# A change to a kernel

A Trainium2 kernel in raw Bass. Each change is traced through the code before it is run; then its result is given, and at the end why.

## The inputs

The reference program's inputs, by name, type and shape:

~~~text
x: float32 [16, 512, 256]
adj: int32 [16, 512, 512]
L0_gnn_Wq: float32 [256, 256]
L0_gnn_Wk: float32 [256, 256]
L0_gnn_Wv: float32 [256, 256]
L0_gnn_Wg: float32 [256, 512]
L0_gnn_bg: float32 [256]
L0_ffn_router_w: float32 [256, 8]
L0_ffn_Wg: float32 [8, 256, 512]
L0_ffn_Wu: float32 [8, 256, 512]
L0_ffn_Wd: float32 [8, 512, 256]
L0_ffn_Sg: float32 [256, 512]
L0_ffn_Su: float32 [256, 512]
L0_ffn_Sd: float32 [512, 256]
~~~

## The kernel

This version passes the check below. Parts that the changes do not touch are left out, as marked.

~~~python
from contextlib import ExitStack
import concourse.bass as bass
from concourse import mybir
P = 128
F32 = mybir.dt.float32
F32R = mybir.dt.float32r
BF16 = mybir.dt.bfloat16
I32 = mybir.dt.int32
U32 = mybir.dt.uint32
ALU = mybir.AluOpType
ACT = mybir.ActivationFunctionType
AX_X = mybir.AxisListType.X
LN_EPS = 1e-5
# ... lines 14 to 26 stand in the diff
    NT = N // P
    NH = 8
    DK = D // NH
    KF = D // P
    HPT = P // DK
    SCALE = float(DK) ** -0.5
# ... lines 33 to 43 stand in the diff
            return ctx.enter_context(nc.sbuf_tensor(name, shape, dt))
        def sem(name):
            return sems.enter_context(nc.semaphore(name))
        banks = [ctx.enter_context(nc.psum_tensor(f"bank{i}", [P, 512], F32)) for i in range(8)]
        S = banks[0:2]
        T = banks[2:4]
        C = banks[4:6]
        G = banks[6:8]
        xn = sb("xn", [P, NT, D])
        xp = sb("xp", [P, NT, D])
        xnp = sb("xnp", [P, NT, D])
        adj_i = sb("adj_i", [P, 2, N], I32)
        bias_q = [sb(f"bias_q{s}", [P, NT, N], BF16) for s in range(2)]
        xt_h = [sb(f"xt_h{s}", [P, KF, N], F32R) for s in range(2)]
        xt_l = [sb(f"xt_l{s}", [P, KF, N], F32R) for s in range(2)]
        QH, QL, KH, KL = range(4)
# ... lines 60 to 71 stand in the diff
        diff = sb("diff", [P, NT, D])
        x1 = sb("x1", [P, NT, D])
        W0, W1, WE, WT = D, D + 1, D + 2, D + 3
        wqkv_h = sb("wqkv_h", [P, KF, 3 * D], F32R)
        wqkv_l = sb("wqkv_l", [P, KF, 3 * D], F32R)
# ... lines 77 to 98 left out
        rstd = sb("rstd", [P, NT])
        rstd2 = sb("rstd2", [P, NT])
# ... lines 101 to 114 left out
        s_set = sem("s_set")
# ... lines 116 to 123 left out
        g_full = sem("g_full")
        g_hi = sem("g_hi")
        g_free = sem("g_free")
        s_ref = [sem(f"s_ref{h}") for h in range(NH)]
        s_full = sem("s_full")
        s_done = sem("s_done")
        p_exp = sem("p_exp")
        t_full = sem("t_full")
        t_free = sem("t_free")
# ... lines 133 to 138 stand in the diff
        s_rstd2 = sem("s_rstd2")
        s_xn2 = sem("s_xn2")
        s_st = sem("s_st")
        s_rt = sem("s_rt")
        s_el = sem("s_el")
# ... lines 144 to 146 left out
        s_held_pe, s_held_dve, s_held_pool, s_held_sp = (sem(f"s_held_{e}") for e in ("pe", "dve", "pool", "sp"))
# ... lines 148 to 167 left out
        UNITS = {p: name for name, p in sorted(UNIT_AT.items(), key=lambda x: x[1])}
# ... lines 169 to 171 left out
        def has(b, name, att, pre, post):
            kind = name[0]
            return late(b) if kind == "R" else post if kind in "CZXL" else pre
        def late(b):
            return b >= 2 if isinstance(b, int) else True
        def unit(b, name):
            return (b + 1) * NU + ORDER.index(name)
        def bank(par, name):
            return G[(par * NU + ORDER.index(name)) % 2]
        def hi_index(b, name):
            return (b + 1) * len(HI) + HI.index(name)
        def iterations(eng, body):
# ... lines 184 to 187 left out
            with eng.Fori(1, (NB - 2) // 2) as i:
                body(i * 2 + 1, 0, True, True, True)
                body(i * 2 + 2, 1, True, True, True)
            body(NB - 1, 0, True, False, True)
            body(NB, 1, False, False, True)
        def behind(b, p, lag, att):
            if p >= lag:
# ... lines 195 to 200 stand in the diff
        def _(sp):
            sp.dma_start(xn[:, :, :], x_t[0]).then_inc(s_x, 16)
            sp.dma_start(z[:, 0:3, :].rearrange("p i d -> p (i d)").rearrange("p (k n) -> p k n", k=1),
                         wqkv[0:P, :].rearrange("(k p) n -> p k n", p=P)).then_inc(s_w, 16)
            sp.dma_start(diff[:, 0:3, :].rearrange("p i d -> p (i d)").rearrange("p (k n) -> p k n", k=1),
                         wqkv[P:2 * P, :].rearrange("(k p) n -> p k n", p=P)).then_inc(s_w, 16)
            sp.dma_start(x1[:, :, :], wgate.rearrange("(k p) n -> p k n", p=P)).then_inc(s_w, 16)
            sp.dma_start(rw[:, :, :], router_w.rearrange("(k p) e -> p k e", p=P)).then_inc(s_w, 16)
            sp.dma_start(bgt[:, :], bg.rearrange("(o d) -> o d", o=1).to_broadcast([P, D])).then_inc(s_w, 16)
            def body(b, par, att, pre, post):
                B = b + 1
                A = b - 1
                if pre:
                    if not isinstance(B, int) or B > 0:
                        sp.wait_ge(g_full, unit(b - 1, "P1") + 1)
                        sp.wait_ge(s_xnst, B * 16)
                        sp.dma_start(xn[:, :, :], x_t[bass.ds(B, 1)].rearrange("o p i d -> p (o i) d")
# ... lines 218 to 221 left out
                if post:
                    sp.wait_ge(s_d, A * 2)
                    sp.wait_ge(s_xnst, A * 16 + 16)
                    dyn = not isinstance(A, int)
                    sp.dma_start(xp[:, :, :], x_t[bass.ds(A, 1)].rearrange("o p i d -> p (o i) d")
                                 if dyn else x_t[A]).then_inc(s_xp, 16)
# ... lines 228 to 239 stand in the diff
                    for r in {6: [0, 1, 2, 3], 7: [4, 5, 6, 7]}.get(h, []):
# ... lines 241 to 247 stand in the diff
                        for rows, (a, c) in enumerate([(QH, KH), (QL, KH), (QH, KL)]):
                            sp.dma_start(f32(stack[DK * rows:DK * rows + DK, r, :, :]),
                                         f32(qk[DK * j:DK * j + DK, m, a:c + 1:c - a, :])).then_inc(s_ref[r], 16)
                    dyn = not isinstance(A, int)
                    if h == 6 and post:
                        sp.wait_ge(s_mix, A * 2 + 2)
                        sp.dma_start(x1_t[bass.ds(A, 1)].rearrange("o p i d -> p (o i) d")
                                     if dyn else x1_t[A], x1[:, :, :]).then_inc(s_st, 16)
                    if h == 7 and post:
                        sp.wait_ge(g_free, unit(b, "X1") + 1)
# ... lines 258 to 261 left out
            sp.wait_ge(s_st, NB * 32)
        @block.tensor
        def _(pe):
            pe.wait_ge(s_const, 9)
            def split(out, lh, ll, rh, rl, first, last):
                pe.matmul(out, lh, rh, start=first, stop=False)
                pe.matmul(out, lh, rl, start=False, stop=False)
                return pe.matmul(out, ll, rh, start=False, stop=last)
            def turn(out, src, kf):
                for i in range(NT):
                    last = pe.transpose(out[:, P * i:P * i + P], src[:, i, P * kf:P * kf + P], ident[:, :])
                return last
            def do_unit(b, par, name):
                B, A = b + 1, b - 1
                o = bank(par, name)
                k = int(name[1])
                s = par
                if not (isinstance(b, int) and b == -1 and ORDER.index(name) == 0):
                    pe.wait_ge(g_free, unit(b, name) - 1)
                if name[0] == "P":
                    pe.wait_ge(s_xn, B * NT + NT)
# ... lines 283 to 289 stand in the diff
                        last = split(o[:, :], wqkv_h[:, kf, c0:c0 + P], wqkv_l[:, kf, c0:c0 + P],
                                     xt_h[s][:, kf, :], xt_l[s][:, kf, :], kf == 0, kf == KF - 1)
                elif name[0] == "V":
                    for ii in range(2):
                        i = 2 * k + ii
                        for kf in range(KF):
                            last = split(o[:, D * ii:D * ii + D], xt_h[s][:, kf, P * i:P * i + P],
# ... lines 297 to 304 stand in the diff
                    pe.matmul(o[:, 0:D], ones2[0:2, :], bg2[0:2, :], start=True, stop=False)
                    for kf in range(KF):
                        split(o[:, 0:D], xt_h[s][:, kf, tok], xt_l[s][:, kf, tok],
                              wg_h[:, KF + kf, :], wg_l[:, KF + kf, :], False, False)
                    for kf in range(KF):
                        last = split(o[:, 0:D], ct_h[:, kf, tok], ct_l[:, kf, tok],
                                     wg_h[:, kf, :], wg_l[:, kf, :], False, kf == KF - 1)
                elif name[0] == "X":
                    pe.wait_ge(s_xn2, A * NT + NT)
                    last = turn(o, xn2, k)
                elif name[0] == "L":
                    pe.wait_ge(g_free, unit(b, "X1") + 1)
                    zt = z[:, :, :].rearrange("p i d -> p (i d)")
                    for i in range(NT):
                        for kf in range(KF):
                            last = pe.matmul(o[:, E * i:E * i + E], zt[:, N * kf + P * i:N * kf + P * i + P],
                                             rw[:, kf, :], start=kf == 0, stop=kf == KF - 1)
                elif name[0] == "R":
                    pe.wait_ge(s_rt, (b - 2) * RT + RT_MB)
                    for i in range(NT):
# ... lines 325 to 327 left out
                        last = pe.matmul(o[:, E * i:E * i + E], ones_b[:, :], msum[:, :], start=False, stop=True)
                last.then_inc(g_full, 1)
            def body(b, par, att, pre, post):
                here = 1 - par
                for h in range(NH):
                    for t in range(NT):
# ... lines 334 to 344 stand in the diff
                            n = eb * POS + ep
                            pe.wait_ge(p_exp, n + 1)
                            if not isinstance(eb, int) or eb > 0 or ep >= 2:
                                pe.wait_ge(t_free, n - 1)
                            for kt in range(NT):
                                last = pe.transpose(T[ep % 2][:, P * kt:P * kt + P],
                                                    pf[ep % RING][:, P * kt:P * kt + P], ident[:, :])
                            last.then_inc(t_full, 1)
                        if p in UNITS:
                            name = UNITS[p]
                            if has(b, name, att, pre, post):
                                do_unit(b, par, name)
                            else:
# ... lines 358 to 375 stand in the diff
        def _(act):
            act.wait_ge(s_w, 80)
            zf = z[:, :, :].rearrange("p i d -> p (i d)")
            df = diff[:, :, :].rearrange("p i d -> p (i d)")
            act.activation(wqkv_h[:, 0, :], zf[:, 0:3 * D], ACT.Copy).then_inc(s_set, 1)
            act.activation(wqkv_h[:, 1, :], df[:, 0:3 * D], ACT.Copy).then_inc(s_set, 1)
            act.activation(wg_h[:, :, :], x1[:, :, :], ACT.Copy).then_inc(s_set, 1)
            def evacuate(b, par, name):
                B, A = b + 1, b - 1
                o = bank(par, name)
                k = int(name[1])
                act.wait_ge(g_full, unit(b, name) + 1)
                if name[0] in "VZXL":
                    act.wait_ge(g_free, unit(b, name))
                if name[0] == "P":
                    act.activation(xt_h[par][:, k, :], o[:, :], ACT.Copy).then_inc(g_hi, 1)
                elif name[0] in "QK":
                    if name == "Q0":
                        for h in range(NH):
                            act.wait_ge(s_ref[h], B * 48)
# ... lines 396 to 403 stand in the diff
                    act.activation(z[:, k, :], o[:, 0:D], ACT.Tanh, scale=0.5).then_inc(g_free, 1)
                elif name[0] == "C":
                    act.activation(ct_h[:, k, :], o[:, :], ACT.Copy).then_inc(g_hi, 1)
                elif name[0] == "X":
                    act.wait_ge(s_mix, A * 2 + 1)
                    act.activation(zf[:, N * k:N * k + N], o[:, :], ACT.Copy).then_inc(g_free, 1)
                elif name[0] == "L":
                    act.wait_ge(s_rt, A * RT)
                    act.activation(lg[:, :, :], o[:, 0:NT * E].rearrange("p (i e) -> p i e", e=E),
                                   ACT.Copy).then_inc(g_free, 1)
            def second_choice(A):
                act.wait_ge(s_rt, A * RT + RT_DL)
                act.activation(el[:, :], dl[:, :], ACT.Exp).then_inc(s_el, 1)
            def att_before(b):
                return not isinstance(b, int) or b >= 1
            def body(b, par, att, pre, post):
                A = b - 1
                for h in range(NH):
                    for t in range(NT):
                        p = h * NT + t
                        if p - 1 in UNITS:
# ... lines 425 to 427 left out
                            elif has(b, name, att, pre, post):
                                evacuate(b, par, name)
                            else:
                                act.wait_ge(g_full, unit(b, name) + 1)
                                if name in HI:
                                    act.wait_ge(g_hi, hi_index(b, name))
                                else:
                                    act.wait_ge(g_free, unit(b, name))
                                act.nop().then_inc(g_hi if name in HI else g_free, 1)
                        eb, ep, was = behind(b, p, EVAC, att)
# ... lines 438 to 453 stand in the diff
            second_choice(NB - 1)
        @block.vector
        def _(dve):
            zf = z[:, :, :].rearrange("p i d -> p (i d)")
# ... lines 458 to 466 stand in the diff
                dve.tensor_copy(iota_e[:, :], iota_i[:, :]).then_inc(s_rt0, 1)
# ... lines 468 to 474 stand in the diff
                dve.tensor_tensor(bg2[:, :], bgt[:, :], f32(bgh[:, :]), ALU.subtract).then_inc(s_lo, 1)
                dve.wait_ge(s_lo, 4)
                dve.tensor_copy(bg2[0:1, :], bgh[0:1, :]).then_inc(s_lo, 1)
                dve.wait_ge(s_lo, 5)
                dve.wait_ge(s_rt0, 4)
                dve.nop().then_inc(s_set, 2)
            def low(b, par, name):
                B, A = b + 1, b - 1
                o = bank(par, name)
# ... lines 484 to 486 left out
                else:
                    dve.wait_ge(g_full, unit(b, name) + 1)
                dve.wait_ge(g_free, unit(b, name))
                if name[0] == "P":
                    dve.tensor_tensor(xt_l[par][:, k, :], o[:, :], f32(xt_h[par][:, k, :]), ALU.subtract).then_inc(g_free, 1)
                elif name[0] in "QK":
                    hi, lo = (QH, QL) if name[0] == "Q" else (KH, KL)
                    dve.tensor_tensor(qk[:, k, lo, :], o[:, :], f32(qk[:, k, hi, :]), ALU.subtract).then_inc(g_free, 1)
                elif name[0] == "C":
                    dve.tensor_tensor(ct_l[:, k, :], o[:, :], f32(ct_h[:, k, :]), ALU.subtract).then_inc(g_free, 1)
                elif name[0] == "R":
                    dve.tensor_tensor(posb[:, :, :], o[:, 0:NT * E].rearrange("p (i e) -> p i e", e=E),
                                      start_e[:, :].rearrange("p (o e) -> p o e", o=1).to_broadcast([P, NT, E]),
                                      ALU.add).then_inc(g_free, 1)
            def skip(b, name):
                if name in HI:
                    dve.wait_ge(g_hi, hi_index(b, name) + 1)
                else:
                    dve.wait_ge(g_full, unit(b, name) + 1)
                dve.wait_ge(g_free, unit(b, name))
                dve.nop().then_inc(g_free, 1)
# ... lines 508 to 510 left out
                    dve.bn_stats(st[:, i, :], src[:, i, :]).then_inc(s, 1)
            def variance(st, m, va, s, base):
                dve.wait_ge(s, base + NT)
                dve.nop().then_inc(s_held_dve, 1)
                for i in range(NT):
# ... lines 516 to 536 stand in the diff
                    dve.max(mx8[:, i, :], lg[:, i, :]).then_inc(s_rt, 1)
                dve.wait_ge(s_rt, rt + RT_MAX)
                dve.nop().then_inc(s_held_dve, 1)
                for i in range(NT):
                    dve.max_index(ix8[:, i, :], mx8[:, i, :], lg[:, i, :]).then_inc(s_rt, 1)
                dve.wait_ge(s_rt, rt + RT_IX)
                dve.tensor_copy(ef[:, :, :], ix8[:, :, 0:2]).then_inc(s_rt, 1)
            def mark(A):
# ... lines 545 to 547 left out
                dve.tensor_tensor(oh, ef[:, :, :].rearrange("p i (k o) -> p (i k) o", o=1)
                                  .to_broadcast([P, 2 * NT, E]),
                                  iota_e[:, :].rearrange("p (o e) -> p o e", o=1)
                                  .to_broadcast([P, 2 * NT, E]), ALU.is_equal).then_inc(s_rt, 1)
# ... lines 552 to 558 left out
            def weigh(A):
                rt = A * RT
                wv = xn2[:, :, W0:W1 + 1]
# ... lines 562 to 565 left out
                dve.reciprocal(wv[:, :, 0], ea[:, :]).then_inc(s_rt, 1)
                dve.wait_ge(s_rt, rt + RT_W0)
                dve.tensor_copy(xn2[:, :, WE], ef[:, :, 0]).then_inc(s_rt, 1)
                dve.tensor_scalar(xn2[:, :, WT], xn2[:, :, WT], float(N), None, ALU.add).then_inc(s_rt, 1)
                dve.tensor_tensor(wv[:, :, 1], el[:, :], wv[:, :, 0], ALU.mult).then_inc(s_rt, 1)
            def place(b, par):
                rt = (b - 2) * RT
                dve.wait_ge(g_full, unit(b, "R0") + 1)
                low(b, par, "R0")
                dve.tensor_tensor(msum[:, :], msum[:, :], msd[:, :], ALU.add).then_inc(s_rt, 1)
                dve.wait_ge(g_free, unit(b, "R0") + 1)
                oh = onehot[:, :, :].rearrange("p (i k) e -> p i k e", k=2)
                dve.tensor_tensor(pick[:, :, :, :], oh, posb[:, :, :].rearrange("p i (o e) -> p i o e", o=1)
                                  .to_broadcast([P, NT, 2, E]), ALU.mult).then_inc(s_rt, 1)
# ... lines 580 to 585 left out
            def body(b, par, att, pre, post):
                B, A = b + 1, b - 1
                for h in range(NH):
                    for t in range(NT):
                        p = h * NT + t
# ... lines 591 to 603 stand in the diff
                            name = UNITS[p - 2]
                            if name[0] in "PQKC" and has(b, name, att, pre, post):
# ... lines 606 to 614 stand in the diff
                        if pre and p == DVE_AT["var"]:
                            dve.wait_ge(s_xn, B * NT)
                            variance(stats, mv, vr, s_stat, B * (2 * NT + 1))
                        if isinstance(b, int) and b == -1 and p == UNIT_AT["P1"] + 2:
                            prepare()
                        if pre and p in (DVE_AT["bias0"], DVE_AT["bias1"]):
                            k = 0 if p == DVE_AT["bias0"] else 1
                            dve.wait_ge(s_adj, B * 32 + 16 * k + 16)
                            if not isinstance(b, int) or b >= 1:
                                dve.wait_ge(s_done, b * POS)
                            dve.tensor_scalar(bias_q[par][:, 2 * k:2 * k + 2, :], adj_i[:, :, :], 0.0, MASKED,
                                              ALU.is_equal, ALU.mult).then_inc(s_bias, 1)
                        if post and p == DVE_AT["gate"]:
                            dve.wait_ge(g_free, unit(b, "Z3") + 1)
                            dve.wait_ge(s_d, A * 2 + 2)
                            dve.scalar_tensor_tensor(out=df[:, :], in0=zf[:, :], scalar=1.0, in1=df[:, :],
                                                     op0=ALU.add, op1=ALU.mult).then_inc(s_mix, 1)
                        if post and p == DVE_AT["x1"]:
                            dve.wait_ge(s_mix, A * 2 + 1)
                            x1f = x1[:, :, :].rearrange("p i d -> p (i d)")
                            dve.scalar_tensor_tensor(out=x1f, in0=df[:, :], scalar=0.5, in1=x1f,
                                                     op0=ALU.mult, op1=ALU.add).then_inc(s_mix, 1)
                        if post and p == DVE_AT["stat2"]:
                            dve.wait_ge(s_mix, A * 2 + 2)
                            statistics(x1, stats2, s_stat2, A * (2 * NT + 1))
# ... lines 640 to 647 stand in the diff
                            weigh(b - 2)
# ... lines 649 to 654 stand in the diff
        @block.gpsimd
        def _(pool):
            for m in (ident, ident_b):
                pool.memset(m[:, :], 0.0).then_inc(s_const, 1)
            pool.memset(below[:, :], 1.0).then_inc(s_const, 1)
# ... lines 660 to 662 left out
            for m in (ident, ident_b):
# ... lines 664 to 670 left out
            def scatter(A, j):
                if j == 0:
                    pool.wait_ge(s_rt, A * RT + RT_IDX)
                    pool.nop().then_inc(s_held_pool, 1)
                i, k = j // 2, j % 2
                pool.indirect_dma_start(
                    out=xg_dram, out_offset=bass.IndirectOffsetOnAxis(ap=idx[:, i, k:k + 1], axis=0),
                    in_=xn2[:, i, :], in_offset=None).then_inc(s_scat, 16)
            def body(b, par, att, pre, post):
                B, A = b + 1, b - 1
                for p in range(POS):
                    if p in SCATTER_AT and (b >= 2 if isinstance(b, int) else True):
                        scatter(b - 2, SCATTER_AT[p])
                    if pre and p == POOL_AT["rstd"]:
                        pool.wait_ge(s_stat, B * (2 * NT + 1) + 2 * NT + 1)
                        pool.wait_ge(s_xn, B * NT)
                        pool.tensor_tensor(rstd[:, :], vr[:, :], mhalf[:, :], ALU.pow).then_inc(s_rstd, 1)
                    if pre and p == POOL_AT["xn"]:
                        pool.wait_ge(s_rstd, B + 1)
                        pool.nop().then_inc(s_held_pool, 1)
                        for i in range(NT):
# ... lines 692 to 707 stand in the diff
                        pool.tensor_tensor(rstd2[:, :], vr2[:, :], mhalf[:, :], ALU.pow).then_inc(s_rstd2, 1)
                    if post and p == POOL_AT["xn2"]:
                        pool.wait_ge(s_rstd2, A + 1)
                        pool.wait_ge(s_scat, A * 16 * 2 * NT)
                        pool.nop().then_inc(s_held_pool, 1)
                        for i in range(NT):
                            pool.tensor_scalar(xn2[:, i, 0:D], x1[:, i, :], mv2[:, i, 0:1], rstd2[:, i:i + 1],
                                               ALU.subtract, ALU.mult).then_inc(s_xn2, 1)
            iterations(pool, body)
def ffn_phase(nc, sems, w_dram, xt2_dram, x1_dram, xg_dram, out, ident, msum, xn2, idx, s_scat, nb, region,
              experts, inter):
    D = out.shape[1]
# ... lines 720 to 722 left out
    NT = BLOCK // P
# ... lines 724 to 735 left out
    with ctx:
        def sb(name, shape, dt=F32):
            return ctx.enter_context(nc.sbuf_tensor(name, shape, dt))
        def sem(name):
            return sems.enter_context(nc.semaphore(name))
        banks = [ctx.enter_context(nc.psum_tensor(f"fbank{i}", [P, 512], F32)) for i in range(8)]
        GB, UB, TB, OB = banks[0:2], banks[2:4], banks[4:6], banks[6:8]
# ... lines 743 to 806 left out
        g_full = sem("g_fullb")
# ... lines 808 to 814 left out
        s_held_dve, s_held_pool, s_held_sp = (sem(f"f_held_{e}") for e in ("dve", "pool", "sp"))
# ... lines 816 to 840 left out
        def _(pool):
# ... lines 842 to 853 left out
            for j in range(2 * NT):
                pool.indirect_dma_start(
                    out=xg_dram, out_offset=bass.IndirectOffsetOnAxis(ap=idx[:, j // 2, j % 2:j % 2 + 1], axis=0),
                    in_=xn2[:, j // 2, :], in_offset=None).then_inc(s_scat, 16)
# ... lines 858 to 863 left out
            def add(n, s, first):
# ... lines 865 to 872 left out
                pool.nop().then_inc(s_held_pool, 1)
# ... lines 874 to 887 left out
        def _(sp):
# ... lines 889 to 914 left out
            def body(n, s, shared, before, after):
# ... lines 916 to 925 left out
                if after is not None:
# ... lines 927 to 930 left out
                    sp.nop().then_inc(s_held_sp, 1)
                    if after:
                        load_shared(n + 1, 1 - s)
                    else:
# ... lines 935 to 938 left out
                        if not before:
                            sp.wait_ge(s_tk, (n - SH) * TK)
                            sp.nop().then_inc(s_held_sp, 1)
# ... lines 942 to 958 left out
        def _(pe):
            def turn(n, s):
                pe.wait_ge(s_xb[s], (n - s) * 8 + 16)
                for k in range(KF):
                    if not isinstance(n, int) or n > SH:
                        pe.wait_ge(x_lo, n * 2 + k - 1)
                    for i in range(NT):
                        last = pe.transpose(TB[k][:, P * i:P * i + P], xb[s][:, i, P * k:P * k + P], ident[:, :])
                    last.then_inc(x_full, 1)
            def split(out_, lh, ll, rh, rl, first, last):
                pe.matmul(out_, lh, rh, start=first, stop=False)
                pe.matmul(out_, lh, rl, start=False, stop=False)
                return pe.matmul(out_, ll, rh, start=False, stop=last)
            def gate_up(n, s, m, shared):
# ... lines 973 to 976 left out
                for w, (bank, free, full) in enumerate([(GB, s_sg, g_full), (UB, s_am, u_full)]):
# ... lines 978 to 981 left out
                    for k in range(KF):
                        c = CH * w + inter * k + P * m
                        last = split(bank[m % 2][:, :], wh[ws][:, c:c + P], wl[ws][:, c:c + P],
                                     xh[s][:, k, :], xl[s][:, k, :], k == 0, k == KF - 1)
                    last.then_inc(full, 1)
            def down(n, s, shared):
# ... lines 988 to 990 left out
                for j in range(2):
# ... lines 992 to 995 left out
                    for ii in range(2):
                        i = 2 * j + ii
                        for m in range(MT):
                            c = 2 * CH + D * m
                            last = split(OB[j][:, D * ii:D * ii + D], ah[s][:, m, P * i:P * i + P],
                                         al[s][:, m, P * i:P * i + P], wh[ws][:, c:c + D], wl[ws][:, c:c + D],
                                         m == 0, m == MT - 1)
                    last.then_inc(y_full, 1)
            pe.wait_ge(s_ones, 1)
            pe.matmul(OB[0][:, 0:experts], fones[:, :], msum[:, :], start=True, stop=True).then_inc(s_cnt, 1)
            def body(n, s, shared, before, after):
                gate_up(n, s, 0, shared)
                gate_up(n, s, 1, shared)
                if after is False:
                    turn(n + 1, 1 - s)
# ... lines 1011 to 1017 left out
        def _(act):
            def high(n, s, shared):
# ... lines 1020 to 1023 left out
                for k in range(KF):
                    if not shared:
                        act.wait_ge(x_full, (n - SH) * 2 + k + 1)
                    act.activation(xh[s][:, k, :], flat(s)[:, BLOCK * k:BLOCK * k + BLOCK] if shared else TB[k][:, :],
                                   ACT.Copy).then_inc(x_hi, 1)
            def out_(n, s, first):
# ... lines 1030 to 1034 left out
                for j in range(2):
                    act.wait_ge(y_full, n * 2 + j + 1)
                    for ii in range(2):
                        i = 2 * j + ii
                        last = act.activation(yb[s][:, i, :], OB[j][:, D * ii:D * ii + D], ACT.Copy,
                                              scale=wt[s][:, i:i + 1])
                    last.then_inc(s_y[j], 1)
            def silu(n, s, m):
                k0 = n * MT + m
                act.wait_ge(g_full, k0 + 1)
# ... lines 1045 to 1048 left out
                act.activation(ah[s][:, m, :], am[m % 2][:, :], ACT.Copy).then_inc(s_ah, 1)
# ... lines 1050 to 1062 left out
        def _(dve):
# ... lines 1064 to 1068 left out
            def over(a, shape, pattern):
                return a.rearrange(pattern, o=1).to_broadcast(shape)
# ... lines 1071 to 1086 left out
            def mul(n, s, m):
# ... lines 1088 to 1092 left out
                dve.tensor_tensor(am[m % 2][:, :], sg[m % 2][:, :], UB[m % 2][:, :], ALU.mult).then_inc(s_am, 1)
# ... lines 1094 to 1103 left out
            def take(n, s):
# ... lines 1105 to 1111 left out
                dve.nop().then_inc(s_held_dve, 1)
# ... lines 1113 to 1116 left out
                dve.scalar_tensor_tensor(out=wa[:, :], in0=xb[s][:, :, WE], scalar=own[:, 0:1], in1=xb[s][:, :, W0],
                                         op0=ALU.is_equal, op1=ALU.mult).then_inc(s_tk, 1)
                dve.scalar_tensor_tensor(out=wb[:, :], in0=xb[s][:, :, WE], scalar=own[:, 0:1], in1=xb[s][:, :, W1],
                                         op0=ALU.not_equal, op1=ALU.mult).then_inc(s_tk, 1)
                dve.wait_ge(s_tk, t0 + 4)
                dve.tensor_tensor(wt[s][:, :], wa[:, :], wb[:, :], ALU.add).then_inc(s_tk, 1)
            def count_blocks():
# ... lines 1124 to 1132 left out
                dve.tensor_scalar(est[:, :], ef[:, :], float(region), None, ALU.mult).then_inc(s_k, 1)
                dve.tensor_scalar(jr[:, :], jf[:, :], float(BLOCK), None, ALU.mult).then_inc(s_k, 1)
# ... lines 1135 to 1140 left out
                chain(dve.tensor_tensor_scan(cum[:, :], ones_e[:, :], nblk[:, :], 0.0, ALU.mult, ALU.add))
                chain(dve.tensor_tensor(base[:, :], cum[:, :], nblk[:, :], ALU.subtract))
                chain(dve.scalar_tensor_tensor(out=shift[:, :], in0=base[:, :], scalar=float(BLOCK), in1=est[:, :],
                                               op0=ALU.mult, op1=ALU.subtract))
# ... lines 1145 to 1154 left out
            def tables():
                dve.tensor_tensor(tstart[:, :], cnt[:, :], est[:, :], ALU.add).then_inc(s_k, 1)
                dve.tensor_scalar(trf[:, :], ge1[:, :, experts - 1], float(UNUSED), None, ALU.mult).then_inc(s_k, 1)
                chain(dve.tensor_tensor(rows[:, :, :], rows[:, :, :], ge0[:, :, :], ALU.mult))
                dve.tensor_tensor(ge1[:, :, :], ge0[:, :, :], over(ef[:, :], [P, NR, experts], "p (o e) -> p o e"),
                                  ALU.mult).then_inc(s_k, 1)
# ... lines 1161 to 1201 left out
def program(nc, x, adj, wqkv, wgate, bg, router_w, w_all, out):
# ... lines 1203 to 1212 left out
    with ExitStack() as ctx:
        def sb(name, shape, dt=F32):
            return ctx.enter_context(nc.sbuf_tensor(name, shape, dt))
        ident = sb("ident", [P, P])
        msum = sb("msum", [P, experts], BF16)
        xn2 = sb("xn2", [P, n // P, XW])
        idx = sb("idx", [P, n // P, 2], U32)
        s_scat = ctx.enter_context(nc.semaphore("s_scat"))
        attention_phase(nc, ctx, x, adj, wqkv, wgate, bg, router_w, xn_dram, x1_dram, xt2_dram, xg_dram,
                        ident, msum, xn2, idx, s_scat, region)
        ffn_phase(nc, ctx, w_all, xt2_dram, x1_dram, xg_dram, out, ident, msum, xn2, idx, s_scat, nb, region,
                  experts, inter)
def kernel(x, adj, L0_gnn_Wq, L0_gnn_Wk, L0_gnn_Wv, L0_gnn_Wg, L0_gnn_bg, L0_ffn_router_w,
# ... lines 1226 to 1233 left out
    arrays = {
        "x": np.asarray(x),
        "adj": np.asarray(adj),
        "wqkv": np.concatenate([np.asarray(w).T for w in (L0_gnn_Wq, L0_gnn_Wk, L0_gnn_Wv)], axis=1),
        "wgate": np.asarray(L0_gnn_Wg).T,
# ... lines 1239 to 1254 left out
~~~

## The check

Each version is built for the chip and then run in the instruction-level simulator with its race detector on. The run must end, and the outputs must be finite and agree with the reference within bounds. A version can fail by a data race, a semaphore race, a deadlock, NaN or inf, wrong values, a read of memory that it has not written, or a refusal by the build. The simulator fills memory that was never written with NaN and refuses most reads of bytes that still belong to an earlier tile.

## Change 1, to the kernel above

~~~diff
--- before.py
+++ after.py
@@ -14,13 +14,13 @@
 MASKED = -1e30
 BLOCK = 512
 XW = 256 + 4
-UNIT_AT = {"R0": 1, "C0": 6, "C1": 7, "Z0": 10, "Z1": 11, "Z2": 12, "Z3": 13, "P0": 14, "P1": 15, "Q0": 18,
-           "K0": 19, "Q1": 20, "K1": 21, "V0": 22, "V1": 23, "X0": 24, "X1": 25, "L0": 28}
-ACT_AT = {"exp": 0}
-DVE_AT = {"mark": 0, "weigh": 2, "place": 3, "stat": 4, "var": 5, "bias0": 8, "gate": 15, "x1": 16,
-          "stat2": 17, "var2": 18, "bias1": 20, "choose": 30}
-POOL_AT = {"rstd": 6, "xn": 7, "diff": 9, "x1": 11, "rstd2": 19, "xn2": 20}
-SCATTER_AT = {3: 0, 4: 1, 5: 2, 10: 3, 12: 4, 13: 5, 14: 6, 15: 7}
+UNIT_AT = {"R0": 4, "C0": 9, "C1": 10, "Z0": 13, "Z1": 14, "Z2": 15, "Z3": 16, "P0": 17, "P1": 18, "Q0": 20,
+           "K0": 21, "Q1": 22, "K1": 23, "V0": 24, "V1": 25, "X0": 27, "X1": 28, "L0": 30}
+ACT_AT = {"exp": 3}
+DVE_AT = {"choose": 1, "mark": 2, "weigh": 4, "place": 6, "stat": 9, "var": 10, "bias0": 12, "gate": 18, "x1": 19,
+          "stat2": 20, "var2": 21, "bias1": 26}
+POOL_AT = {"rstd": 11, "xn": 12, "diff": 9, "x1": 14, "rstd2": 22, "xn2": 23}
+SCATTER_AT = {7: 0, 8: 1, 15: 2, 16: 3, 17: 4, 18: 5, 19: 6, 20: 7}
 def attention_phase(nc, sems, x, adj, wqkv, wgate, bg, router_w, xn_dram, x1_dram, xt2_dram, xg_dram,
                     ident, msum, xn2, idx, s_scat, region):
     NB, N, D = x.shape
@@ -33,11 +33,13 @@
     E = router_w.shape[1]
     TURN = 2
     EVAC = 2
-    PV = 4
-    NORM = 2 * NT
+    PV = 10
+    BACK = 22
     RING = 4
+    GRP = 4
+    TB_ = 2 * GRP
+    HALF = 2 * P
     POS = NH * NT
-    VW = DK + 2
     ctx = ExitStack()
     with ctx:
         def sb(name, shape, dt=F32):
@@ -60,12 +62,14 @@
         qk = sb("qk", [P, KF, 4, N], F32R)
         stack = sb("stack", [P, NH, 2, N], F32R)
         SR = 3 * DK
-        v = [sb(f"v{s}", [P, NT, NH, VW]) for s in range(2)]
+        v = [sb(f"v{s}", [P, NT, NH, DK]) for s in range(2)]
         pf = [sb(f"pf{i}", [P, N]) for i in range(RING)]
-        pt = [sb(f"pt{i}", [P, NT, P]) for i in range(RING)]
+        pt = [sb(f"pt{i}", [P, GRP, NT, HALF]) for i in range(2)]
+        ct = [sb(f"ct{i}", [P, N]) for i in range(2)]
         nmax = sb("nmax", [P, RING])
-        rden = sb("rden", [P, NH, NT])
-        c_tok = [sb(f"c_tok{s}", [P, NT, D]) for s in range(2)]
+        den = sb("den", [P, 2, NT, GRP])
+        rden = sb("rden", [P, 2, NT, GRP])
+        c_tok = sb("c_tok", [P, NT, D])
         ct_h = sb("ct_h", [P, KF, N], F32R)
         ct_l = sb("ct_l", [P, KF, N], F32R)
         z = sb("z", [P, NT, D])
@@ -133,6 +137,8 @@
         pv = sem("pv")
         s_norm = sem("s_norm")
         s_den = sem("s_den")
+        s_ct = sem("s_ct")
+        b_full = sem("b_full")
         s_d = sem("s_d")
         s_mix = sem("s_mix")
         s_stat2 = sem("s_stat2")
@@ -195,6 +201,8 @@
                 return b, p - lag, att
             before = att if not isinstance(b, int) else 0 < b <= NB
             return b - 1, p - lag + POS, before
+        def tile_of(p):
+            return p // 16, p // 8 % 2, p % GRP, 2 * (p // 8 % 2) + p % 8 // GRP
         def f32(t):
             return t.bitcast(F32)
         @block.sync
@@ -228,12 +236,12 @@
                     sp.dma_start(xnp[:, :, :], xn_t[bass.ds(A, 1)].rearrange("o p i d -> p (o i) d")
                                  if dyn else xn_t[A]).then_inc(s_xp, 16)
                 for h in range(NH):
-                    if h == 2 and pre:
+                    if h == 4 and pre:
                         sp.wait_ge(s_xn, B * NT + NT)
                         sp.dma_start(xn_t[B] if isinstance(B, int) else
                                      xn_t[bass.ds(B, 1)].rearrange("o p i d -> p (o i) d"),
                                      xn[:, :, :]).then_inc(s_xnst, 16)
-                    if h == 3 and pre:
+                    if h == 4 and pre:
                         sp.wait_ge(s_bias, B * 2 + 1)
                         sp.dma_start(adj_i[:, :, :], (adj_t[B] if isinstance(B, int) else
                                      adj_t[bass.ds(B, 1)].rearrange("o p i n -> p (o i) n"))[:, 2:4]).then_inc(s_adj, 16)
@@ -241,7 +249,7 @@
                         if not pre:
                             continue
                         if att:
-                            sp.wait_ge(s_full, b * POS + r * NT + NT)
+                            sp.wait_ge(s_full, b * POS + 16 * (r // GRP) + 12 + r % GRP + 1)
                             sp.nop().then_inc(s_held_sp, 1)
                         m, j = r // HPT, r % HPT
                         sp.wait_ge(g_free, unit(b, "K0" if m == 0 else "K1") + 1)
@@ -283,7 +291,7 @@
                     last = turn(o, xn, k)
                 elif name[0] in "QK":
                     if isinstance(b, int) and b == -1:
-                        pe.wait_ge(s_set, 15)
+                        pe.wait_ge(s_set, 7)
                     pe.wait_ge(g_free, unit(b, "P1") + 1)
                     c0 = (D if name[0] == "K" else 0) + P * k
                     for kf in range(KF):
@@ -297,8 +305,8 @@
                                          xt_l[s][:, kf, P * i:P * i + P], wqkv_h[:, kf, 2 * D:],
                                          wqkv_l[:, kf, 2 * D:], kf == 0, kf == KF - 1)
                 elif name[0] == "C":
-                    pe.wait_ge(s_norm, A * NH + NH)
-                    last = turn(o, c_tok[s], k)
+                    pe.wait_ge(s_norm, A * 2 + 2)
+                    last = turn(o, c_tok, k)
                 elif name[0] == "Z":
                     pe.wait_ge(g_free, unit(b, "C1") + 1)
                     tok = slice(P * k, P * k + P)
@@ -334,11 +342,13 @@
                         p = h * NT + t
                         if att:
                             n = b * POS + p
-                            if t == 0:
-                                pe.wait_ge(s_ref[h], b * 48 + 48)
+                            g, r, j, tq = tile_of(p)
+                            hd = GRP * g + j
+                            if tq == 0:
+                                pe.wait_ge(s_ref[hd], b * 48 + 48)
                             if not isinstance(b, int) or b > 0 or p >= 2:
                                 pe.wait_ge(s_done, n - 1)
-                            pe.matmul(S[p % 2][:, :], stack[0:SR, h, 0, P * t:P * t + P], stack[0:SR, h, 1, :],
+                            pe.matmul(S[p % 2][:, :], stack[0:SR, hd, 0, P * tq:P * tq + P], stack[0:SR, hd, 1, :],
                                       start=True, stop=True).then_inc(s_full, 1)
                         eb, ep, was = behind(b, p, TURN, att)
                         if was:
@@ -358,18 +368,28 @@
                                 pe.wait_ge(g_full, unit(b, name))
                                 pe.nop().then_inc(g_full, 1)
                         eb, ep, was = behind(b, p, PV, att)
-                        if was:
-                            eh, et = ep // NT, ep % NT
+                        if was and ep % TB_ < NT:
+                            g, r, kt = ep // 16, ep // TB_ % 2, ep % TB_
                             vs = v[here if ep <= p else par]
-                            if ep == 0:
-                                pe.wait_ge(g_free, unit(eb - 1, "V1") + 1)
-                            if et == 0 and not (isinstance(eb, int) and eb == 0 and eh < 2):
-                                pe.wait_ge(s_norm, eb * NH + eh - 1)
-                            pe.wait_ge(t_free, eb * POS + ep + 1)
-                            for kt in range(NT):
-                                last = pe.matmul(C[eh % 2][:, VW * et:VW * et + DK + 1], pt[ep % RING][:, kt, :],
-                                                 vs[:, kt, eh, 0:DK + 1], start=kt == 0, stop=kt == NT - 1)
-                            last.then_inc(pv, 1)
+                            if kt == 0:
+                                if ep == 0:
+                                    pe.wait_ge(g_free, unit(eb - 1, "V1") + 1)
+                                if r == 0 and (not isinstance(eb, int) or eb > 0):
+                                    pe.wait_ge(s_norm, eb * 2 + g - 1)
+                                pe.wait_ge(t_free, eb * POS + ep + TB_)
+                            for j in range(GRP):
+                                last = pe.matmul(C[g][DK * j:DK * j + DK, HALF * r:HALF * r + HALF],
+                                                 vs[:, kt, GRP * g + j, :], pt[r][:, j, kt, :],
+                                                 start=kt == 0, stop=kt == NT - 1)
+                            if kt == NT - 1:
+                                last.then_inc(pv, 1)
+                        eb, ep, was = behind(b, p, BACK + 1, att)
+                        if was and ep % 16 == 0:
+                            g = ep // 16
+                            pe.wait_ge(s_ct, eb * 2 + g + 1)
+                            for i in range(NT):
+                                last = pe.transpose(C[g][:, P * i:P * i + P], ct[g][:, P * i:P * i + P], ident[:, :])
+                            last.then_inc(b_full, 1)
             iterations(pe, body)
             do_unit(NB + 1, NB % 2, "R0")
         @block.scalar
@@ -396,8 +416,8 @@
                     act.activation(qk[:, k, QH if name[0] == "Q" else KH, :], o[:, :], ACT.Copy).then_inc(g_hi, 1)
                 elif name[0] == "V":
                     if att_before(b):
-                        act.wait_ge(pv, b * POS)
-                    act.activation(v[par][:, 2 * k:2 * k + 2, :, 0:DK].rearrange("p i h d -> p (i h) d"),
+                        act.wait_ge(pv, b * 4)
+                    act.activation(v[par][:, 2 * k:2 * k + 2, :, :].rearrange("p i h d -> p (i h) d"),
                                    o[:, :].rearrange("p (j d) -> p j d", d=DK), ACT.Copy).then_inc(g_free, 1)
                 elif name[0] == "Z":
                     act.wait_ge(s_st, A * 32)
@@ -438,16 +458,28 @@
                         if was:
                             n = eb * POS + ep
                             act.wait_ge(t_full, n + 1)
-                            if not isinstance(eb, int) or eb > 0 or ep >= RING:
-                                act.wait_ge(pv, n + 1 - RING)
-                            act.activation(pt[ep % RING][:, :, :], T[ep % 2][:, :].rearrange("p (k q) -> p k q", q=P),
+                            if ep % TB_ == 0 and (not isinstance(eb, int) or eb > 0 or ep >= 16):
+                                act.wait_ge(pv, eb * 4 + ep // TB_ - 1)
+                            g, r, j, tq = tile_of(ep)
+                            act.activation(pt[r][:, j, :, P * (tq % 2):P * (tq % 2) + P],
+                                           T[ep % 2][:, :].rearrange("p (k q) -> p k q", q=P),
                                            ACT.Copy).then_inc(t_free, 1)
                         if att:
                             n = b * POS + p
-                            r = p % RING
+                            i = p % RING
+                            g, r, j, tq = tile_of(p)
+                            if p % 16 == 0 and (not isinstance(b, int) or b > 0):
+                                act.wait_ge(s_norm, b * 2 + g - 1)
                             act.wait_ge(s_done, n + 1)
-                            act.activation(pf[r][:, :], pf[r][:, :], ACT.Exp, bias=nmax[:, r:r + 1],
-                                           scale=-1.0).then_inc(p_exp, 1)
+                            act.activation(pf[i][:, :], pf[i][:, :], ACT.Exp, bias=nmax[:, i:i + 1], scale=-1.0,
+                                           accum_out=den[:, g, tq, j:j + 1]).then_inc(p_exp, 1)
+                        eb, ep, was = behind(b, p, BACK, att)
+                        if was and ep % 16 == 0:
+                            g = ep // 16
+                            act.wait_ge(pv, eb * 4 + 2 * g + 2)
+                            if not isinstance(eb, int) or eb > 0:
+                                act.wait_ge(b_full, eb * 2 + g - 1)
+                            act.activation(ct[g][:, :], C[g][:, :], ACT.Copy).then_inc(s_ct, 1)
                         if p == ACT_AT["exp"] and late(b):
                             second_choice(b - 2)
             iterations(act, body)
@@ -458,9 +490,6 @@
             df = diff[:, :, :].rearrange("p i d -> p (i d)")
             dve.memset(f32(ones2[:, :]), 1.0).then_inc(s_set, 1)
             def prepare():
-                for s in range(2):
-                    for i in range(NT):
-                        dve.memset(v[s][:, i, :, DK:DK + 2], 1.0).then_inc(s_set, 1)
                 dve.memset(msum[:, :], 0.0).then_inc(s_rt0, 1)
                 dve.wait_ge(s_const, 9)
                 dve.tensor_scalar(xn2[:, :, WT], tok_i[:, :], -float(N), None, ALU.add).then_inc(s_rt0, 1)
@@ -468,7 +497,7 @@
                 dve.wait_ge(s_rt0, 3)
                 dve.tensor_scalar(start_e[:, :], iota_e[:, :], float(region), None, ALU.mult).then_inc(s_rt0, 1)
                 dve.tensor_copy(bgh[:, :], bgt[:, :]).then_inc(s_set, 1)
-                dve.wait_ge(s_set, 13)
+                dve.wait_ge(s_set, 5)
                 dve.tensor_tensor(wqkv_l[:, 0, :], zf[:, 0:3 * D], f32(wqkv_h[:, 0, :]), ALU.subtract).then_inc(s_lo, 1)
                 dve.tensor_tensor(wqkv_l[:, 1, :], df[:, 0:3 * D], f32(wqkv_h[:, 1, :]), ALU.subtract).then_inc(s_lo, 1)
                 dve.tensor_tensor(wg_l[:, :, :], x1[:, :, :], f32(wg_h[:, :, :]), ALU.subtract).then_inc(s_lo, 1)
@@ -516,21 +545,23 @@
                     dve.bn_aggr(m[:, i, :], st[:, i, :]).then_inc(s, 1)
                 dve.wait_ge(s, base + 2 * NT)
                 dve.tensor_scalar(va[:, :], m[:, :, 1], LN_EPS, None, ALU.add).then_inc(s, 1)
-            def normalise(b, h, s):
-                dve.wait_ge(pv, b * POS + h * NT + NT)
-                if h == 0 and (not isinstance(b, int) or b >= 2):
-                    dve.wait_ge(s_d, b * 2 - 2)
+            def normalise(b, g):
+                dve.wait_ge(b_full, b * 2 + g + 1)
+                dve.wait_ge(p_exp, b * POS + 16 * g + 16)
+                if g == 0 and (not isinstance(b, int) or b >= 1):
+                    dve.wait_ge(s_d, b * 2)
                     dve.nop().then_inc(s_held_dve, 1)
-                    dve.wait_ge(g_full, unit(b - 1, "C1") + 1)
-                o = C[h % 2][:, 0:NT * VW].rearrange("p (i w) -> p i w", w=VW)
-                dve.reciprocal(rden[:, h, :], o[:, :, DK]).then_inc(s_den, 1)
-                dve.wait_ge(s_den, b * NH + h + 1)
-                dve.tensor_tensor(c_tok[s][:, :, DK * h:DK * h + DK], o[:, :, 0:DK],
-                                  rden[:, h, :].rearrange("p (i o) -> p i o", o=1).to_broadcast([P, NT, DK]),
-                                  ALU.mult).then_inc(s_norm, 1)
-            def choose(b, A):
+                    dve.wait_ge(g_full, unit(b, "C1") + 1)
+                    dve.nop().then_inc(s_held_dve, 1)
+                dve.reciprocal(rden[:, g, :, :], den[:, g, :, :]).then_inc(s_den, 1)
+                dve.wait_ge(s_den, b * 2 + g + 1)
+                dve.tensor_tensor(c_tok[:, :, P * g:P * g + P].rearrange("p i (j d) -> p i j d", d=DK),
+                                  C[g][:, :].rearrange("p (i j d) -> p i j d", j=GRP, d=DK),
+                                  rden[:, g, :, :].rearrange("p i (j o) -> p i j o", o=1)
+                                  .to_broadcast([P, NT, GRP, DK]), ALU.mult).then_inc(s_norm, 1)
+            def choose(A):
                 rt = A * RT
-                dve.wait_ge(g_free, unit(b, "L0") + 1)
+                dve.wait_ge(g_free, unit(A + 1, "L0") + 1)
                 dve.wait_ge(s_rt, rt)
                 dve.nop().then_inc(s_held_dve, 1)
                 for i in range(NT):
@@ -591,13 +622,14 @@
                         if att:
                             n = b * POS + p
                             r = p % RING
+                            tq = tile_of(p)[3]
                             dve.wait_ge(s_full, n + 1)
                             if p == 0:
                                 dve.wait_ge(s_bias, b * 2 + 2)
                             if not isinstance(b, int) or b > 0 or p >= RING:
                                 dve.wait_ge(t_full, n + 1 - RING)
                             dve.nop().then_inc(s_held_dve, 1)
-                            dve.tensor_tensor_reduce(pf[r][:, :], S[p % 2][:, :], bias_q[1 - par][:, t, :], -SCALE,
+                            dve.tensor_tensor_reduce(pf[r][:, :], S[p % 2][:, :], bias_q[1 - par][:, tq, :], -SCALE,
                                                      -3.0 * MASKED, ALU.add, ALU.min,
                                                      nmax[:, r:r + 1]).then_inc(s_done, 1)
                         if p - 2 in UNITS:
@@ -606,9 +638,9 @@
                                 low(b, par, name)
                             elif name[0] in "PQKC" or (name == "R0" and not late(b)):
                                 skip(b, name)
-                        eb, ep, was = behind(b, p, NORM, att)
-                        if was and t == 0:
-                            normalise(eb, ep // NT, 1 - par if ep <= p else par)
+                        eb, ep, was = behind(b, p, BACK + 2, att)
+                        if was and ep % 16 == 0:
+                            normalise(eb, ep // 16)
                         if pre and p == DVE_AT["stat"]:
                             dve.wait_ge(s_x, B * 16 + 16)
                             statistics(xn, stats, s_stat, B * (2 * NT + 1))
@@ -640,8 +672,8 @@
                         if post and p == DVE_AT["var2"]:
                             dve.wait_ge(s_xn2, A * NT)
                             variance(stats2, mv2, vr2, s_stat2, A * (2 * NT + 1))
-                        if post and p == DVE_AT["choose"]:
-                            choose(b, A)
+                        if late(b) and p == DVE_AT["choose"]:
+                            choose(b - 2)
                         if late(b) and p == DVE_AT["mark"]:
                             mark(b - 2)
                         if late(b) and p == DVE_AT["weigh"]:
@@ -649,6 +681,7 @@
                         if late(b) and p == DVE_AT["place"]:
                             place(b, par)
             iterations(dve, body)
+            choose(NB - 1)
             mark(NB - 1)
             weigh(NB - 1)
             place(NB + 1, NB % 2)
@@ -692,16 +725,16 @@
                             pool.tensor_scalar(xn[:, i, :], xn[:, i, :], mv[:, i, 0:1], rstd[:, i:i + 1],
                                                ALU.subtract, ALU.mult).then_inc(s_xn, 1)
                     if post and p in (POOL_AT["diff"], POOL_AT["x1"]):
-                        pool.wait_ge(s_norm, A * NH + NH)
+                        pool.wait_ge(s_norm, A * 2 + 2)
                         pool.wait_ge(s_xp, A * 32 + 32)
                         if p == POOL_AT["diff"]:
                             pool.wait_ge(s_mix, A * 2)
-                            pool.tensor_tensor(diff[:, :, :], xnp[:, :, :], c_tok[par][:, :, :],
+                            pool.tensor_tensor(diff[:, :, :], xnp[:, :, :], c_tok[:, :, :],
                                                ALU.subtract).then_inc(s_d, 1)
                         else:
                             pool.wait_ge(s_st, A * 32)
                             pool.wait_ge(s_xn2, A * NT)
-                            pool.tensor_tensor(x1[:, :, :], xp[:, :, :], c_tok[par][:, :, :],
+                            pool.tensor_tensor(x1[:, :, :], xp[:, :, :], c_tok[:, :, :],
                                                ALU.add).then_inc(s_d, 1)
                     if post and p == POOL_AT["rstd2"]:
                         pool.wait_ge(s_stat2, A * (2 * NT + 1) + 2 * NT + 1)
~~~

### Trace

Step 1. Hunks in order.
- Position tables: units, DVE, Pool, ACT and scatter slots move; `choose` goes to position 1 of a later block.
- Constants: PV=10, BACK=22, GRP=4, TB_=8, HALF=256; VW goes.
- Buffers: `v` loses its ones column; `pt` is two [P,4,4,256]; new `ct`, `den`; `rden` reshaped; one `c_tok`.
- Semaphores `s_ct`, `b_full`; helper `tile_of`.
- SP: stores of xn and load of adj at h==4; `stack` reload threshold.
- PE: `s_set` 7; C unit reads `c_tok`; new score order; PV into `C[g]` partition slices; back transpose into `C[g]`.
- ACT: `v` guard `b*4`; `pt` evacuation; `accum_out`; copy `C[g]` to `ct[g]`.
- DVE: ones memsets removed, `s_set` 5; `normalise`; `choose(A)`; `bias_q` index `tq`.
- Pool: `s_norm` thresholds; `c_tok` unslotted.

Step 2. Tile order. With N=512, D=256: NT=4, NH=8, POS=32. p=0 gives (g0,r0,j0,tq0), p=4 (0,0,0,1), p=8 (0,1,0,2), p=15 (0,1,3,3), p=31 (1,1,3,3). Each (head, tq) appears once. Score, `bias_q` and `den` use the same tuple. `if tq == 0` waits `s_ref[hd]` at p=0..3 and 16..19, each head's first use.

Step 3. Is `stack` reloaded too early? Head r last scores at p = 16g+12+j. SP waits `b*POS + 16*(r//GRP) + 12 + r%GRP + 1`, exactly that matmul. For r=7 this is b*32+32, the end of the block; the next need for head 7 is p=19 of the next block, and PE needs nothing that SP issues after this wait to reach p=31.

Step 4. `pt`. Positions 0..7 fill `pt[0]`, 8..15 `pt[1]`, 16..23 `pt[0]`. At ep=16 ACT waits pv >= eb*4+1, which (g0,r0) posts. At ep=24 it waits 2. For eb>0, ep=0 waits eb*4-1, the old (g1,r0); ep=8 waits eb*4, the old (g1,r1). PE starts a group on `t_free >= eb*POS + ep + TB_`: at p=10 eight evacuations, ACT's p=9 work. Group ep=24..27 runs at p=2..5 of the next block and needs `t_free` 32, given at p=1. No cycle.

Step 5. PV shapes and bits. Stationary `vs[:, kt, hd, :]` is [128,32], moving is [128,256], output is 32 partitions at 0/32/64/96 and 1 KiB of one bank. Would the four interleaved groups clear one another's bits? The Trainium skill's PSUM page says a first matmul clears the bank times the written quadrants, and groups in different quadrants are independent; each j owns one quadrant. r=1 starts after r=0's kt=3, so its clear loses bits only, not r=0's data. The tensor page says matmuls complete in program order, so one increment on j=3, kt=3 covers all.

Step 6. Who orders `C[g]`? ACT copies on pv >= eb*4+2g+2 (PE p=21, ACT p=22). PE transposes on `s_ct >= eb*2+g+1` at p=23. DVE reads on `b_full >= b*2+g+1` at p=24. The next PV with r==0 waits `s_norm >= eb*2+g-1`, the previous block's normalise of that g. For g=1 the positions are 6, 7 and 8 of the next block. `ct[g]` is rewritten only after `b_full >= eb*2+g-1`. The chain is closed at each handover.

Step 7. Layout. `ct` column is 256r+128(tq%2) = 128tq; transposing slice i gives C[g][q, 128i+32j+d]. `normalise` views it as (i j d) and scales by rden[g,i,j]; `den[:, g, tq, j]` matches. The broadcast view has three free dimensions, like the `pick` operation that stands.

Step 8. `den` and `rden`. All 16 values of g are written at p=16g..16g+15; DVE waits `p_exp >= b*POS+16*g+16`. ACT rewrites after `s_norm >= b*2+g-1`; for g=1 it waits at p=16 on DVE's p=8. `rden` rewrites follow earlier reads: g=0 through `s_d`, whose Pool operations waited `s_norm`, and g=1 through PV's own `s_norm` wait and then `b_full`.

Step 9. Does the single `c_tok` get overwritten while in use? At block b, p=24, g=0 writes after `s_d >= b*2` (both Pool reads of A=b-1, at p=9 and 14) and after `g_full` of C1 at b. g=1 follows later on DVE. For b=0 there was no reader. C0 at p=9 waits `A*2+2`, met at DVE p=8, which needs nothing of PE later than its score at p=8.

Step 10. `v`. Attention b reads v[1-par]; leftovers of b-1 have ep > p and read v[par]. ACT overwrites v[par] at p=25 after pv >= b*4, complete at p=5. No reader of the ones column remains.

Step 11. `s_set`: ACT 3, ones2 1, bgh 1 = 5; plus 2 = 7. `prepare` runs at DVE p=20 after P1's low part; PE's Q0 waits at p=20, and nothing in `prepare` waits for it.

Step 12. Router. `choose(b-2)` at p=1 waits L0 of b-1, scored at 30 and evacuated at 31. Order: choose 1, mark 2, ACT exp 3, weigh 4, R0 at 4, place 6, scatter 7. Block b covers A=b-2 up to NB-2 and the tail adds NB-1. Could `weigh` overwrite xn2 under a scatter of b-3? L0 of b-1 follows X0, which waited `s_xn2`, whose writer waited `s_scat >= A*16*2*NT`; that orders it. lg is guarded by `s_rt >= A*RT`.

Step 13. Unit spacing. Q0..K1 at 20..23 are freed at DVE 22..25. PE Q1 at 22 needs Q0 freed at DVE 22, which needs only the score issued earlier in PE's p=22. L0 at 30 needs X1, freed at ACT 29. SP's h==4 needs `s_xn` (Pool 12) and `s_bias` (DVE 12); bias1 is at 26.

Step 14. Tail. At b=NB, `behind` still yields NB-1 for p below the lag: PV to p=5, copy 6, transpose 7, normalise 8.

Step 15. Space per partition: `pt` 8192 to 32768, `ct` +4096, `c_tok` -4096, `v` -512, `den` +128: +24192. The large named buffers come to 188416 bytes with wg_h and wg_l (declarations left out, sized by their use); xn2, ident and bias rows bring it to about 197000, against about 212,800. The other small tables are left out but would have to exceed 15 KB.

Step 16. No fault was found. The riskiest new access is the transpose back onto `C[g]` after ACT reads it, closed by `pe.wait_ge(s_ct, eb * 2 + g + 1)`, with reuse closed by the `s_norm` wait at r==0. Residual doubt lies in left-out lines and in the accumulator output. The forecast is a pass.

Verdict before the run: it passes the check (chance of passing: 80 in 100).

### Result

The version passed the check. It also gave the right result on a Trainium2 chip.

## Why change 1 passed

A near version deadlocked:

~~~text
DeadlockException: Deadlock detected!
simulate(): machine quiescent with 15 timeline(s) still parked — deadlock:
  Core 0: DVE waits for ACT, ACT waits for DVE.
  The program has branches, so an instruction said to be still to come may never run.
  Core 0: DVE is stuck at I-5729 (EventSemaphore, just before kernel.py:632): g_free (Sem114) is 17 and must be >= 18. ACT I-4201 (EventSemaphore, just before kernel.py:464) would add 1, but comes 15 instructions after I-4168, where ACT is stuck; 119 more instructions would add to it.
[cut]
~~~

From that version to this one:

~~~diff
--- before.py
+++ after.py
@@ -16,5 +16,5 @@
 XW = 256 + 4
 UNIT_AT = {"R0": 4, "C0": 9, "C1": 10, "Z0": 13, "Z1": 14, "Z2": 15, "Z3": 16, "P0": 17, "P1": 18, "Q0": 20,
-           "K0": 21, "Q1": 22, "K1": 23, "V0": 24, "V1": 25, "X0": 28, "X1": 29, "L0": 31}
+           "K0": 21, "Q1": 22, "K1": 23, "V0": 24, "V1": 25, "X0": 27, "X1": 28, "L0": 30}
 ACT_AT = {"exp": 3}
 DVE_AT = {"choose": 1, "mark": 2, "weigh": 4, "place": 6, "stat": 9, "var": 10, "bias0": 12, "gate": 18, "x1": 19,
~~~

The easiest place to break is the end of the block. ACT evacuates a unit under `if p - 1 in UNITS:`, one position after PE runs it, and p stops at 31. A unit at 31 would need p = 32; at p = 0 the test looks for -1, which is never there. `"L0": 30` keeps L0's evacuation at p = 31.

The near version has `"L0": 31`. PE still posts L0's `g_full` (by its stand-in nop in block -1), but ACT never reaches its evacuation or its stand-in `act.nop()`. Eighteen units per block make block -1 post only 17 `g_free` increments. The first wait for the missing one is R0 of block 0, where `unit(b, name)` is 18. `skip` runs it on DVE at p = 6, just before the `tensor_tensor_reduce` of p = 7. That fits "g_free (Sem114) is 17 and must be >= 18". ACT is then likely parked on `act.wait_ge(s_done, n + 1)`, which DVE no longer feeds. The increment the message calls still to come sits behind that wait and belongs to a later unit.

The rule comes from the code: a unit's position plus its reader's lag must stay below POS. X0 and X1 move as well, but 28 and 29 would still fit ACT's lag. That split of the edit was not run.

The trace in hindsight. The forecast was right. Steps 12 and 13 come nearest the real risk: "evacuated at 31" and "L0 at 30 needs X1, freed at ACT 29" are correct, but neither says that 31 is the last position ACT has, so the bound was met without being tested. The line named as riskiest, the `s_ct` wait, is a real guard, though not the one the near version broke. Step 15's 188416 and +24192 recount correctly; its total rested on left-out declarations, and the build settles that it fits. The pass also settles the legality of `accum_out` into `den`, and the chip gave the right result.

To carry over. When a software-pipelined schedule moves a unit, add each consuming engine's lag to its new position and check that the sum stays inside the block's loop, unless the code carries that lag into the next block as `behind` does. Then count the semaphore increments per block against the first wait of the next.
